# A change to a kernel

A Trainium2 kernel in Tile. Each change is traced through the code before it is run; then its result is given, and at the end why.

## The inputs

The reference program's inputs, by name, type and shape:

~~~text
x: float32 [64, 32, 256]
ctx_1024: float32 [64, 257, 256]
L0_xattn_Wq: float32 [256, 256]
L0_xattn_bq: float32 [256]
L0_xattn_Wk: float32 [256, 256]
L0_xattn_bk: float32 [256]
L0_xattn_Wv: float32 [256, 256]
L0_xattn_bv: float32 [256]
L0_xattn_Wo: float32 [256, 256]
L0_xattn_bo: float32 [256]
L0_attn_Wqkv: float32 [256, 768]
L0_attn_bqkv: float32 [768]
L0_attn_Wout: float32 [256, 256]
L0_attn_bout: float32 [256]
L0_attn_Wgate: float32 [256, 256]
L0_attn_bgate: float32 [256]
L0_attn_pos_bias: float32 [40, 16]
L0_ffn_w_gate: float32 [768, 256]
L0_ffn_w_up: float32 [768, 256]
L0_ffn_w_down: float32 [256, 768]
L1_xattn_Wq: float32 [256, 256]
L1_xattn_bq: float32 [256]
L1_xattn_Wk: float32 [256, 256]
L1_xattn_bk: float32 [256]
L1_xattn_Wv: float32 [256, 256]
L1_xattn_bv: float32 [256]
L1_xattn_Wo: float32 [256, 256]
L1_xattn_bo: float32 [256]
L1_attn_Wqkv: float32 [256, 768]
L1_attn_bqkv: float32 [768]
L1_attn_W1p: float32 [256, 64]
L1_attn_W2p: float32 [256, 64]
L1_attn_plucker_scale: float32 [16]
L1_attn_Wout: float32 [256, 256]
L1_attn_bout: float32 [256]
L1_ffn_w1_w: float32 [1024, 256]
L1_ffn_w1_s: float32 [1024]
L1_ffn_w2_w: float32 [1024, 256]
L1_ffn_w2_s: float32 [1024]
L1_ffn_h1_w: float32 [1024, 1024]
L1_ffn_h1_s: float32 [1024]
L1_ffn_h2_w: float32 [1024, 1024]
L1_ffn_h2_s: float32 [1024]
L1_ffn_w3_w: float32 [256, 1024]
L1_ffn_w3_s: float32 [256]
~~~

## The kernel

This version passes the check below. Parts that the changes do not touch are left out, as marked.

~~~python
from contextlib import ExitStack
import numpy as np
import concourse.bass as bass
import concourse.tile as tile
from concourse import bass_isa, mybir
from concourse._compat import with_exitstack
from concourse.masks import make_identity
F32 = mybir.dt.float32
F32R = mybir.dt.float32r
I32 = mybir.dt.int32
I16 = mybir.dt.int16
AF = mybir.ActivationFunctionType
# ... lines 13 to 15 left out
B, L, D, S = 64, 32, 256, 257
H, HD = 16, 16
NT = B * L
P = 128
NTILE = NT // P
NST = NTILE // 4
# ... lines 22 to 51 left out
def tile_perceiver(ctx: ExitStack, tc: tile.TileContext, d: dict, out: bass.AP):
    nc = tc.nc
    const = ctx.enter_context(tc.tile_pool(name="const", bufs=1))
    small = ctx.enter_context(tc.tile_pool(name="small", bufs=3))
# ... lines 56 to 65 left out
    def mm_bank(i):
        return bank("mm") if i % 2 == 0 or "sc" not in ps else bank("sc")
    x = const.tile([P, NTILE, D], F32, tag="x", name="x")
# ... lines 69 to 113 left out
    mask0 = bc(causal, 1, 32)
# ... lines 115 to 159 left out
            nc.tensor.matmul(
                pm, lhsT=w[:, k, c0 : c0 + P], rhs=src[:, k, :], start=(k == 0), stop=(k == 1)
            )
        return pm
    def proj_qk(pool, w, c0, src, bias, tag):
        o = pool.tile([P, 2, ST], F32, tag=tag, name=tag, bufs=2)
        for m in range(2):
            pm = proj_T(w, c0 + m * P, src, m)
            nc.scalar.activation(o[:, m, :], pm, AF.Identity, bias=col(bias, m))
        return o
    def row2(pool, name):
        r2 = pool.tile([P, 2, D], F32, tag=f"r_{name}", name="row2", bufs=1)
        nc.gpsimd.tensor_copy(r2, bc(row(name), 1, 2))
        return r2
    def proj_v(w, c0, src, r2, vz):
        pm = bank("mm")
        for i in range(2):
            for k in range(2):
                nc.tensor.matmul(
                    pm[:, i * D : (i + 1) * D],
                    lhsT=src[:, k, i * P : (i + 1) * P],
                    rhs=w[:, k, c0 : c0 + D],
                    start=(k == 0), stop=(k == 1),
                )
        nc.vector.tensor_tensor(
            vz.rearrange("p i q c e -> p (i q) c e")[:, :, 0:3:2, :],
            pm.rearrange("p (q c e) -> p q c e", c=2, e=HD),
            r2.rearrange("p i (q c e) -> p (i q) c e", c=2, e=HD),
            ALU.add,
        )
    def pair_scores(qT, kb, extra=None):
        if "sc2" in ps:
            sc = ps["sc2"].tile([P, 2, 512], F32, tag="sc2", name="sc2")
        else:
            sc = ps["s4"].tile([P, 4, 512], F32, tag="s4", name="s4")[:, 0:2]
        for i in range(2):
            c0 = i * 256
            if extra is not None:
                lT, jb = extra
                for b in range(4):
                    at = i * P + b * L
                    for r in range(2):
                        rs = slice(64 * r, 64 * r + 64)
                        nc.tensor.matmul(
                            sc[b * L : (b + 1) * L, r, c0 : c0 + 256],
                            lhsT=lT[rs, at : at + L],
                            rhs=jb[rs, 4 * i + b].rearrange("p h s -> p (h s)"),
                            start=True, stop=False,
                        )
            for m in range(2):
                for b in range(4):
                    at = i * P + b * L
                    for r in range(2):
                        rs = slice(64 * r, 64 * r + 64)
                        nc.tensor.matmul(
                            sc[b * L : (b + 1) * L, r, c0 + m * P : c0 + (m + 1) * P],
                            lhsT=qT[rs, m, at : at + L],
                            rhs=kb[rs, m, 4 * i + b].rearrange("p h s -> p (h s)"),
                            start=extra is None, stop=extra is None or m == 1,
                        )
        return sc
    def pair_exp(pool, sc, mask):
        sm = pair_masked(pool, sc, mask)
        pair_shift(sm)
        nc.scalar.activation(sm, sm, AF.Exp)
        return sm
    def pair_masked(pool, sc, mask, bufs=2):
        sm = pool.tile([P, 32, L], F32, tag="sm", name="sm", bufs=bufs)
        nc.vector.tensor_tensor(
            sm, sc.rearrange("p r (x s) -> p (r x) s", s=L), mask, ALU.add
# ... lines 230 to 245 stand in the diff
        pt = pool.tile([P, 32, L], F32, tag="pt", name="pt", bufs=1)
        nc.vector.transpose(
            pt.rearrange("p x l -> p (x l)"), pe.rearrange("p x l -> p (x l)")
        )
        return pt
    def pair_spread(pool, pt, b0=0, b1=4, pb=None):
        if pb is None:
            pb = pool.tile([P, 32, 4, L], F32, tag="pb", name="pb", bufs=2)
        for b in range(b0, b1):
            nc.scalar.activation(pb[:, :, b, :], pt, AF.Copy, scale=bmask[:, b : b + 1])
        return pb
    def pair_sums(pool, pb, vz, gate=None, tag="o"):
        po = bank(tag)
        for i2 in range(2):
            for m in range(2):
                for h2 in range(2):
                    for j in range(4):
                        h8 = 2 * j + h2
                        nc.tensor.matmul(
                            po[32 * j : 32 * j + 32, i2 * 256 + m * P : i2 * 256 + (m + 1) * P],
                            lhsT=vz[:, i2, 4 * m + j, h2 : h2 + 2, :].rearrange("p c e -> p (c e)"),
                            rhs=pb[:, (h8 // 4) * 16 + i2 * 8 + m * 4 + h8 % 4].rearrange(
                                "p b l -> p (b l)"
                            ),
                            start=(h2 == 0), stop=(h2 == 1),
                        )
        oT = pool.tile([P, 2, 2, P], F32, tag="oT2", name="oT2", bufs=2)
        if gate is None:
            nc.scalar.copy(oT, po.rearrange("p (i m n) -> p i m n", i=2, m=2))
        else:
            nc.vector.tensor_tensor(
                oT, po.rearrange("p (i m n) -> p i m n", i=2, m=2),
                gate.rearrange("p m (i n) -> p i m n", i=2), ALU.mult,
            )
        return oT
    def pair_out(n, oT, w, tag="o"):
        py = bank(tag)
        for i2 in range(2):
            for m in range(2):
                nc.tensor.matmul(
                    py[:, i2 * D : (i2 + 1) * D], lhsT=oT[:, i2, m, :], rhs=w[:, m, :],
                    start=(m == 0), stop=(m == 1),
                )
        xs = x[:, 2 * n : 2 * n + 2, :]
        nc.vector.tensor_tensor(xs, py.rearrange("p (i e) -> p i e", i=2), xs, ALU.add)
    def absmax(dst, src):
        nc.vector.tensor_reduce(dst, src, AX.X, ALU.max, apply_absolute_value=True)
    def normalized(pool, n, stats):
        mv, rstd = stats
        xns = []
        for i in range(2):
            xn = pool.tile([P, D], F32, tag="xn", name="xn", bufs=4)
            nc.vector.tensor_scalar(
                xn, x[:, 2 * n + i, :], mv[:, i, 0:1], rstd[:, i : i + 1],
                ALU.subtract, ALU.mult,
            )
            xns.append(xn)
        return xns
    def transposed(xns, dst, mx=None):
        pt = bank("mm")
        for k in range(2):
            for i in range(2):
                nc.tensor.transpose(
                    pt[:, k * 2 * P + i * P : k * 2 * P + (i + 1) * P],
                    xns[i][:, k * P : (k + 1) * P], ident,
                )
        nc.scalar.copy(dst, pt.rearrange("p (k n) -> p k n", k=2))
        if mx is not None:
            absmax(mx, pt)
    def norm_T(pool, n, dst, mx=None):
        transposed(normalized(pool, n, ln_stats(2 * n, 2, "pr")), dst, mx)
# ... lines 317 to 328 left out
    def queries_from(pool, pm, bias):
        q = pool.tile([P, 2, 2 * P], F32, tag="qT", name="qT", bufs=2)
        for m in range(2):
            nc.scalar.activation(q[:, m, :], pm[:, m], AF.Identity, bias=col(bias, m))
        return q
    def keys2(pool, w, c0, src, bias):
        pm = proj2(w, c0, src)
        kb = pool.tile([P, 2, 8, 4, L], F32, tag="kb", name="kb", bufs=2)
        bh = bias_of_head[bias]
        for m in range(2):
            for h in range(4):
                nc.scalar.activation(
                    kb[:, m, :, h, :], pm[:, m].rearrange("p (b l) -> p b l", l=L),
                    AF.Identity, bias=bh[:, m, h : h + 1], scale=h4[:, h : h + 1],
                )
        return kb
    def add_row2(n, name):
        xs = x[:, 2 * n : 2 * n + 2, :]
        nc.gpsimd.tensor_tensor(xs, xs, bc(row(name), 1, 2), ALU.add)
    def attend2(pool, n, qT, kb, vz, mask, w, gate=None):
        pe = pair_exp(pool, pair_scores(qT, kb), mask)
        yield
        pb = pair_spread(pool, pair_weights(pool, pe))
        yield
        oT = pair_sums(pool, pb, vz, gate)
        yield
        pair_out(n, oT, w)
    j_lines = const.tile([P, P], F32, tag="j_lines", name="j_lines")
    own_head = const.tile([P, 8], F32, tag="own_head", name="own_head")
    def lines_matrices(pool):
        last = pool.tile([96, 6], F32, tag="last6", name="last6")
        nc.vector.tensor_reduce(
            last, jmat.rearrange("p (h c) -> p c h", c=6), AX.X, ALU.add, apply_absolute_value=True
        )
        place = pool.tile([96, 6], F32, tag="place", name="place")
        for c in range(6):
            nc.vector.tensor_copy(place[:, c : c + 1], last[:, 5 - c : 6 - c])
        to = pool.tile([96, 2, 2, 4, 8], F32, tag="to", name="to")
        nc.gpsimd.memset(to, 0.0)
        hh = h16.rearrange("p (m r h) -> p m r h", m=2, r=2)
        for r in range(2):
            for m in range(2):
                nc.vector.tensor_tensor(
                    to[:, r, m, :, 0:6], bc(hh[:, m, r], 2, 6), bc(place, 1, 4), ALU.mult
                )
        to = to.rearrange("p r m h c -> p (r m h c)")
        among = pool.tile([96, 2, 4], F32, tag="among", name="among")
        nc.vector.tensor_tensor(among, hh[:, :, 0], hh[:, :, 1], ALU.add)
        js = pool.tile([96, 96], F32, tag="js", name="js")
        nc.vector.tensor_scalar(js, jmat, col("plk")[:96], None, ALU.mult)
        pm = bank("mm")
        nc.tensor.matmul(pm[:96, :P], lhsT=js, rhs=to, start=True, stop=True)
        nc.tensor.matmul(
            pm[:, P : P + 8], lhsT=to, rhs=among.rearrange("p m h -> p (m h)"),
            start=True, stop=True,
        )
        half = pool.tile([96, P], F32, tag="half", name="half")
        nc.vector.tensor_copy(half, pm[:96, :P])
        nc.vector.tensor_copy(own_head, pm[:, P : P + 8])
        pm = bank("mm")
        nc.tensor.matmul(pm[:, :P], lhsT=to, rhs=half, start=True, stop=True)
        nc.vector.tensor_copy(j_lines, pm[:, :P])
    def inverse_root(pool, y, v):
        shape = list(v.shape)
        bits = pool.tile(shape, I32, tag="ir_b", name="ir_b")
        nc.vector.tensor_scalar(bits, v.bitcast(I32), 1, None, ALU.arith_shift_right)
        nc.vector.tensor_scalar(
            y.bitcast(I32), bits, -1.0, float(0x5F3759DF), ALU.mult, ALU.add
        )
# ... lines 398 to 407 stand in the diff
            vz = pool.tile([P, 2, 8, 3, HD], F32, tag=f"vz{i}", name=f"vz{i}", bufs=1)
            nc.gpsimd.memset(vz, 0.0)
            vzs.append(vz)
        i = 0
        while True:
            yield vzs[i % n]
            i += 1
    NF = F0 // P
    upto_x1 = ExitStack()
    w_f0 = upto_x1.enter_context(tc.tile_pool(name="w_f0", bufs=1, side="right"))
    wupT = w_f0.tile([P, 2, F0], F32, tag="wupT", name="wupT")
    wgtT = w_f0.tile([P, 2, F0], F32, tag="wgtT", name="wgtT")
    wdnT = w_f0.tile([P, NF, D], F32, tag="wdnT", name="wdnT")
    f0_xT = w_f0.tile([P, NST, 2, ST], F32, tag="f0_xT", name="f0_xT")
    f0_mx = w_f0.tile([P, NTILE // 2], F32, tag="f0_mx", name="f0_mx")
    def dequantize(pool):
        for name, dst, no, ni in (
            ("f0_gt", wgtT, F0, D), ("f0_up", wupT, F0, D), ("f0_dn", wdnT, D, F0),
        ):
            a = no // P
            w = pool.tile([P, a, ni], F32, tag="w", name="w", bufs=1)
            nc.sync.dma_start(w, d[name].rearrange("(a p) i -> p a i", p=P))
            nb = a * ni // 32
            wb = w.rearrange("p a (n e) -> p (a n) e", e=32)
            yield
            s = pool.tile([P, nb], F32, tag="s", name="s", bufs=1)
            nc.vector.tensor_reduce(s, wb, AX.X, ALU.max, apply_absolute_value=True)
            nc.vector.tensor_scalar(s, s, 1.0 / 7.0, 1e-12, ALU.mult, ALU.max)
            rs = pool.tile([P, nb], F32, tag="rs", name="rs", bufs=1)
            nc.vector.reciprocal(rs, s)
            yield
            nc.vector.tensor_tensor(wb, wb, bc(rs, 2, 32), ALU.mult)
            nc.vector.tensor_scalar(w, w, MAGIC, MAGIC, ALU.add, ALU.subtract)
            yield
            nc.vector.tensor_tensor(wb, wb, bc(s, 2, 32), ALU.mult)
            flat = dst.rearrange("p k n -> p (k n)")
            blocks = [(k, j) for k in range(ni // P) for j in range(a)]
            for n0 in range(0, len(blocks), 4):
                yield
                pt = bank("mm")
                for n, (k, j) in enumerate(blocks[n0 : n0 + 4]):
                    nc.tensor.transpose(
                        pt[:, n * P : (n + 1) * P], w[:, j, k * P : (k + 1) * P], ident
                    )
                nc.scalar.copy(flat[:, n0 * P : (n0 + 4) * P], pt)
    with (
        ExitStack() as psx,
        tc.tile_pool(name="w_l0", bufs=1) as wp,
        tc.tile_pool(name="l0", bufs=1) as pool,
    ):
        psum_plan(psx, mm=3, o=1, sc2=2)
        NP2 = NTILE // 2
        c_view = d["ctx32T"].rearrange("(k p) n -> p k n", p=P)
        cTs = {}
        def load_c(n):
            if n < NP2:
                cTs[n] = wp.tile([P, 2, 2 * P], F32, tag="cT", name="cT", bufs=3)
                nc.sync.dma_start(cTs[n], c_view[:, :, n * 2 * P : (n + 1) * 2 * P])
        x0_wq = load_w(wp, "x0_wq", D)
        load_c(0)
        x0_wk = load_w(wp, "x0_wk", D)
        x0_wv = load_w(wp, "x0_wv", D)
        load_x(1)
        load_c(1)
        x0_wo = load_w(wp, "x0_wo", D)
        load_x(2)
        load_c(2)
        load_x(3)
        a0_wqkv = load_w(wp, "a0_wqkv", 3 * D)
# ... lines 477 to 485 left out
        def pair_x0(n):
# ... lines 487 to 489 left out
            vz = next(vzs)
# ... lines 491 to 495 left out
            yield
            yield from attend2(pool, n, qT, kb, vz, mask0, x0_wo)
        def pair_a0(n):
# ... lines 499 to 501 left out
            vz = next(vzs)
# ... lines 503 to 512 left out
            yield
            yield from attend2(pool, n, qT, kb, vz, posb2, a0_wo, gate)
# ... lines 515 to 519 left out
        def go(i):
            if 0 <= i < len(gens):
                next(gens[i], None)
        go(0)
        for s in range(len(gens) + 3):
# ... lines 525 to 532 left out
            if s > 0:
                next(dequantizing, None)
                next(dequantizing, None)
        for _ in dequantizing:
# ... lines 537 to 545 left out
    last_c = const.tile([P, 2, B], F32, tag="last_c", name="last_c")
    ctx_v = d["ctxT"].rearrange("(k p) b s -> p k b s", p=P)
    for k in range(2):
        for b in range(0, B, 16):
# ... lines 550 to 578 left out
    with tc.tile_pool(name="f0", bufs=1, reuse_waits="tile") as pool:
        def scale_of(mx, tag, pre=None):
            m1 = small.tile([P, 1], F32, tag="m1", name="m1")
            nc.vector.tensor_reduce(m1, mx, AX.X, ALU.max)
# ... lines 583 to 599 left out
        NC = 2 * NF
# ... lines 601 to 604 left out
        def project(w, t, c, mx):
# ... lines 606 to 615 left out
            absmax(mx[:, c : c + 1], pm)
        mx = small.tile([P, NC], F32, tag="mx_g", name="mx", bufs=1)
        for c in range(NC):
            project(wgtT, g, c, mx)
            or_bits(weights_of(wck_pool, "wck", 3, *chunks[c]))
        checkp.close()
        sg, rg = scale_of(mx, "g")
        mxu = small.tile([P, NC], F32, tag="mx_u", name="mx", bufs=1)
        mxh = small.tile([P, NC], F32, tag="mx_h", name="mx", bufs=1)
# ... lines 625 to 635 left out
        mx = small.tile([P, NC], F32, tag="mx_o", name="mx", bufs=1)
        for c in range(NC):
# ... lines 638 to 641 left out
            absmax(mx[:, c : c + 1], um)
        shu = small.tile([P, 1], F32, tag="shu", name="shu", bufs=1)
        nc.vector.tensor_tensor(shu, sh, su, ALU.mult)
        so, ro = scale_of(mx, "o", shu)
# ... lines 646 to 677 left out
        tc.tile_pool(name="x1", bufs=1, reuse_waits="tile") as pool,
        tc.tile_pool(name="x1_dram", bufs=1, space=bass.MemoryType.DRAM) as dram,
    ):
# ... lines 681 to 687 left out
        def load_ctx(b2):
            if b2 < B // 2:
# ... lines 690 to 692 left out
        last_v = dram.tile([B, D], F32, tag="last_v", name="last_v")
        def last_values():
            pm = bank("mm")
            for k in range(2):
                nc.tensor.matmul(
                    pm[:B, :D], lhsT=last_c[:, k, :], rhs=x1_wv[:, k, :],
                    start=(k == 0), stop=(k == 1),
                )
            v = pool.tile([B, D], F32, tag="v_last", name="v_last")
            nc.vector.tensor_tensor(v, pm[:B, :D], row("x1_bv")[:B], ALU.add)
            nc.sync.dma_start(last_v, v)
        bs = [{} for _ in range(B)]
        ts = [{} for _ in range(NTILE)]
# ... lines 706 to 752 left out
        def scores(b):
            w = bs[b]
            qb, kb = ts[b // 4]["qb"], w["kb"]
            sc = ps["s4"].tile([P, 4, 512], F32, tag="s4", name="s4")
            for m in range(2):
                for r in range(4):
                    rs = slice(32 * r, 32 * r + 32)
                    nc.tensor.matmul(
                        sc[64 * m : 64 * m + 64, r, :S],
# ... lines 762 to 766 left out
            nc.vector.tensor_reduce(nm, sc[:, :, :S], AX.X, ALU.max, negate=True)
            w.update(sc=sc, nm=nm)
            w["pe"] = pool.tile([P, 4, S], F32, tag="pe", name="pe", bufs=2)
            w["sums"] = small.tile([P, 4], F32, tag="sums4", name="sums", bufs=3)
        def exps(b, r0, r1):
            w = bs[b]
            for r in range(r0, r1):
                nc.scalar.activation(
                    w["pe"][:, r, :], w["sc"][:, r, :S], AF.Exp, bias=w["nm"][:, r : r + 1],
                    accum_out=w["sums"][:, r : r + 1],
                )
        def weights(b):
            w = bs[b]
            pe, t, j = w["pe"], b // 4, b % 4
            rec = small.tile([P, 4], F32, tag="rec4", name="rec", bufs=3)
            nc.vector.reciprocal(rec, w["sums"])
            for r in range(4):
                nc.vector.tensor_scalar(
                    pe[:, r, :SK], pe[:, r, :SK], rec[:, r : r + 1], None, ALU.mult
# ... lines 786 to 789 left out
            for q in range(4):
                of = slice(q * L, (q + 1) * L)
                nc.gpsimd.tensor_tensor(
                    x4[j * L : (j + 1) * L, q // 2, :, q % 2], pe[of, :, SK], rec[of], ALU.mult
# ... lines 794 to 809 left out
        def weigh(b):
            t, j = b // 4, b % 4
            if j == 0:
                ts[t]["po"] = bank("o")
            po, vb, pT = ts[t]["po"], bs[b]["vb"], bs[b]["pT"]
            for m in range(2):
                for c in range(2):
                    for r in range(4):
                        nc.tensor.matmul(
                            po[32 * r : 32 * r + 32, j * P + m * 64 : j * P + (m + 1) * 64],
                            lhsT=vb[:, c, m * P + 32 * r : m * P + 32 * r + 32],
                            rhs=pT[:, c, r, m * 64 : (m + 1) * 64],
                            start=(c == 0), stop=(c == 1),
                        )
# ... lines 824 to 858 left out
        def close_out(t):
            py = bank("mm")
            for k in range(2):
                nc.tensor.matmul(
                    py[:, :D], lhsT=ts[t]["oT"][:, k, :], rhs=x1_wo[:, k, :],
                    start=(k == 0), stop=(k == 1),
                )
            nc.vector.tensor_tensor(x[:, t, :], py[:, :D], x[:, t, :], ALU.add)
        raws = {}
        def last_weights(i):
            if i < len(chunks):
                raws[i] = weights_of(pool, "raw", 2, *chunks[i])
            if i > 2 * NF:
                name, k, _ = chunks[i - 1]
                or_bits(raws[i - 1])
                if name in ("f1_w1", "f1_w2"):
                    if k == 0:
                        f1_first[name] = w_f1a.tile([P, 2, F1], F32R, tag=name, name=name)
                    nc.scalar.copy(f1_first[name][:, k, :], raws[i - 1])
            if i == len(chunks):
                all_bits()
        for b2 in range(3):
            load_ctx(b2)
        stats_of(0)
        normalize(0)
        inputs(0)
        queries(0)
        spread2(0)
        keys_m(0, 0)
        keys_m(0, 1)
        values(0)
        last_values()
        vzs = value_tiles(pool, 2)
        NP = 2 * H
        NP2 = NTILE // 2
        lns = []
        for i in range(2):
            ln = pool.tile([P, 2, H, 8], F32, tag=f"ln{i}", name=f"ln{i}")
            nc.gpsimd.memset(ln, 0.0)
            lns.append(ln)
        r2 = row2(pool, "a1_bv")
        jobs = [{} for _ in range(NP2)]
        def a1_stats(n):
            jobs[n]["stats"] = ln_stats(2 * n, 2, "pr")
        def a1_normalize(n):
            w = jobs[n]
            w["xns"] = normalized(pool, n, w["stats"])
            add_row2(n, "a1_bo")
            w["xT"] = pool.tile([P, 2, 2 * P], F32, tag="xT2", name="xT2", bufs=1)
        def points(n):
            w = jobs[n]
            p1 = pool.tile([P, 2, 2, 2, 16], F32, tag="p1", name="p1")
            p2 = pool.tile([P, 2, 2, 2, 16], F32, tag="p2", name="p2")
            pm = bank("mm")
            for i in range(2):
                for k in range(2):
                    nc.tensor.matmul(
                        pm[:, i * P : (i + 1) * P], lhsT=w["xT"][:, k, i * P : (i + 1) * P],
                        rhs=a1_wp[:, k, :], start=(k == 0), stop=(k == 1),
                    )
            pv = pm[:, : 2 * P].rearrange("p (i q m r c) -> p q i r m c", i=2, q=2, m=2, r=2)
            for q, pq in ((0, p1), (1, p2)):
                for i in range(2):
                    nc.scalar.copy(pq[:, i], pv[:, q, i])
            w["points"] = p1, p2
        def lines(n):
            w = jobs[n]
            p1, p2 = w["points"]
            a = p1.rearrange("p i r m (h c) -> p (i r m h) c", c=4)
            b = p2.rearrange("p i r m (h c) -> p (i r m h) c", c=4)
            w["ln"] = lns[n % 2]
            lv = w["ln"].rearrange("p i h c -> p (i h) c")[:, :, 0:6]
            tmp = pool.tile([P, NP, 6], F32, tag="lt", name="lt")
            c0 = 0
            for f in range(3):
                m = 3 - f
                fa = a[:, :, f : f + 1].to_broadcast([P, NP, m])
                fb = b[:, :, f : f + 1].to_broadcast([P, NP, m])
                sl = slice(c0, c0 + m)
# ... lines 938 to 943 stand in the diff
            nc.vector.tensor_reduce(w["ss"], tmp, AX.X, ALU.add)
        def unit_lines(n):
            w = jobs[n]
# ... lines 947 to 953 stand in the diff
            w = jobs[n]
            pt = bank("mm")
            for i in range(2):
                nc.tensor.transpose(
                    pt[:, i * P : (i + 1) * P], w["ln"][:, i].rearrange("p h c -> p (h c)"), ident
                )
            w["lT"] = pool.tile([P, 2 * P], F32, tag="lT", name="lT", bufs=1)
            nc.scalar.copy(w["lT"], pt[:, : 2 * P])
        def lines_J(n):
            w = jobs[n]
            pj = bank("mm")
            nc.tensor.matmul(pj[:, : 2 * P], lhsT=j_lines, rhs=w["lT"], start=True, stop=True)
            w["jT"] = pool.tile([P, 2 * P], F32, tag="jT", name="jT", bufs=1)
            nc.scalar.copy(w["jT"], pj[:, : 2 * P])
        def by_column(on_dve, dst, src, scale):
            if on_dve:
                nc.vector.tensor_scalar(dst, src, scale, None, ALU.mult)
            else:
                nc.scalar.activation(dst, src, AF.Copy, scale=scale)
        def spread_J(n, h0, h1, dve=()):
            w = jobs[n]
            if h0 == 0:
                w["jb"] = pool.tile([P, 8, 8, L], F32, tag="jb", name="jb", bufs=1)
            for h in range(h0, h1):
                by_column(
                    h in dve, w["jb"][:, :, h, :], w["jT"].rearrange("p (b l) -> p b l", b=8),
                    own_head[:, h : h + 1],
                )
        def a1_keys(n, m):
            w = jobs[n]
            if m == 0:
                w["kb"] = pool.tile([P, 2, 8, 4, L], F32, tag="kb2", name="kb2", bufs=1)
            pm = bank("mm")
            for k in range(2):
                nc.tensor.matmul(
                    pm[:, : 2 * P], lhsT=a1_wqkv[:, k, D + m * P : D + (m + 1) * P],
                    rhs=w["xT"][:, k, :], start=(k == 0), stop=(k == 1),
                )
            for h in range(4):
                nc.scalar.activation(
                    w["kb"][:, m, :, h, :], pm[:, : 2 * P].rearrange("p (b l) -> p b l", l=L),
                    AF.Identity, bias=bias_of_head["a1_bk"][:, m, h : h + 1], scale=h4[:, h : h + 1],
                )
        def a1_queries(n):
            w = jobs[n]
            w["qT"] = queries_from(pool, proj2(a1_wqkv, 0, w["xT"]), "a1_bq")
        def a1_values(n):
            w = jobs[n]
            w["vz"] = next(vzs)
            proj_v(a1_wqkv, 2 * D, w["xT"], r2, w["vz"])
# ... lines 1004 to 1010 stand in the diff
                w["pb"] = pool.tile([P, 32, 4, L], F32, tag="pb", name="pb", bufs=1)
            for b in range(b0, b1):
                by_column(b in dve, w["pb"][:, :, b, :], w["pt"], bmask[:, b : b + 1])
        firsts = {}
        def first_xT(n, i):
            if i == 0:
                firsts[n] = ln_stats(2 * n, 2, "pr")
            elif i == 1:
                firsts[n] = normalized(pool, n, firsts[n])
            else:
                xT = pool.tile([P, 2, 2 * P], F32, tag="xT", name="xT", bufs=1)
# ... lines 1022 to 1061 stand in the diff
                spread_J(n, 4 * (k - 6), 4 * (k - 5))
            elif k == 9:
                nc.scalar.activation(jobs[n]["pe"], jobs[n]["pe"], AF.Exp)
            elif k in (12, 13):
                a1_spread(n, 2 * (k - 12), 2 * (k - 11))
        with tc.manual_schedule(engines={nc.tensor.engine, nc.vector.engine, nc.scalar.engine, nc.gpsimd.engine}):
            for f in range(B):
                n1 = f // 8 + 1
                late = [(f - 12) // 8 - 1, (f - 12) % 8 + 8]
                early = [(f - 12) // 8, (f - 12) % 8]
                steps = [(n, k) for n, k in (late, early) if 0 <= n < NP2]
                swap = f % 8 == 5 and 0 <= (f - 13) // 8 - 1
                if not swap:
                    scores(f)
                if f >= 2:
                    weigh(f - 2)
                if swap:
                    scores(f)
                for n, k in steps:
                    if k == 1:
# ... lines 1082 to 1098 stand in the diff
                    turn(f - 1)
                for n, k in steps:
                    on_pe(n, k)
                if f >= 6 and f % 4 == 2:
                    close_turn((f - 6) // 4)
                if f >= 7 and f % 4 == 3:
                    close_out((f - 7) // 4)
                if n1 < NTILE // 2:
                    if f % 8 == 0:
                        stats_of(n1)
                    elif f % 8 == 3:
                        normalize(n1)
                    elif f % 8 == 4:
                        inputs(n1)
                    elif f % 8 == 5:
                        queries(n1)
                if f % 4 == 2 and f // 4 + 1 < NTILE:
                    spread2(f // 4 + 1)
                if 2 * NF + f <= len(chunks):
                    last_weights(2 * NF + f)
# ... lines 1119 to 1165 stand in the diff
    ps4.close()
    MF = F1 // P
    out_v = out.rearrange("(t p) e -> p t e", p=P)
    lost2 = small.tile([P, 1], F32, tag="lost2", name="lost2", bufs=1)
    nc.gpsimd.partition_all_reduce(lost2, lost1, P, bass_isa.ReduceOp.max)
    flag = small.tile([P, 1], I32, tag="flag", name="flag", bufs=1)
    nc.vector.tensor_scalar(flag, lost2, 0.0, None, ALU.is_gt)
    upto_f1.close()
    general = nc.values_load(flag[0:1, 0:1], min_val=0, max_val=1)
    def add_out(pool, t, po):
        y = pool.tile([P, D], F32, tag="y", name="y", bufs=2)
        nc.vector.tensor_tensor(y, po[:, :D], w3_s, ALU.mult)
        nc.vector.tensor_tensor(y, y, x[:, t, :], ALU.add)
        nc.sync.dma_start(out_v[:, t, :], y)
    def feed_forward_exact(ctx):
        psum_plan(ctx, tr=2, mm=4, o=2)
        wp = ctx.enter_context(tc.tile_pool(name="w_f1", bufs=1))
        pool = ctx.enter_context(tc.tile_pool(name="f1", bufs=1))
        w = dict(f1_first)
        for name, kt, n in F1_W[2:]:
            w[name] = wp.tile([P, kt, n], F32R, tag=name, name=name)
            v = d[name].rearrange("(k p) n -> p k n", p=P)
            step = F1 // n
            for k in range(0, kt, step):
                c = pool.tile([P, step, n], F32, tag="raw", name="raw", bufs=2)
                nc.sync.dma_start(c, v[:, k : k + step, :])
                nc.any.tensor_copy(w[name][:, k : k + step, :], c)
        def mm2(pm, w, k0, c0, hl, n, kt):
            for k in range(kt):
                for part in range(2):
                    nc.tensor.matmul(
                        pm, lhsT=w[:, k, c0 : c0 + P], rhs=hl[k][:, part, :],
                        start=(k == 0 and part == 0), stop=(k == kt - 1 and part == 1),
                    )
        def split(src, dst):
            nc.vector.tensor_copy(dst[:, 0, :], src)
            nc.vector.tensor_tensor(dst[:, 1, :], src, dst[:, 0, :].bitcast(F32), ALU.subtract)
        def parts():
            return pool.tile([P, 2, ST], F32R, tag="hl", name="hl", bufs=15)
        def input_of(st):
            mv, rstd = ln_stats(4 * st, 4, "st")
            xns = []
            for i in range(4):
                xn = pool.tile([P, D], F32, tag="xn", name="xn", bufs=4)
                nc.vector.tensor_scalar(
                    xn, x[:, 4 * st + i, :], mv[:, i, 0:1], rstd[:, i : i + 1],
                    ALU.subtract, ALU.mult,
                )
                xns.append(xn)
            xT = []
            for k in range(2):
                pt = bank("tr")
                for i in range(4):
                    nc.tensor.transpose(
                        pt[:, i * P : (i + 1) * P], xns[i][:, k * P : (k + 1) * P], ident
                    )
                hl = pool.tile([P, 2, ST], F32R, tag="xT", name="xT", bufs=2)
                parts_of(hl, pt)
                xT.append(hl)
            return xT
        xT = [first_x[:, k] for k in range(2)]
        for st in range(NST):
            if st > 0:
                xT = input_of(st)
            h = []
            for m in range(MF):
                pa = bank("mm")
                mm2(pa, w["f1_w1"], 0, m * P, xT, ST, 2)
                pb = bank("mm")
                mm2(pb, w["f1_w2"], 0, m * P, xT, ST, 2)
# ... lines 1236 to 1243 left out
            for name, sc in (("f1_h1", "h1_s"), ("f1_h2", "h2_s")):
                hn = []
                for m in range(MF):
# ... lines 1247 to 1249 left out
                    nc.scalar.activation(g, pm, AF.Gelu, scale=col(sc, m))
# ... lines 1251 to 1254 left out
            for i in range(4):
                po = bank("o")
                for k in range(MF):
                    for part in range(2):
                        nc.tensor.matmul(
                            po[:, :D], lhsT=h[k][:, part, i * P : (i + 1) * P],
                            rhs=w["f1_w3"][:, k, :],
                            start=(k == 0 and part == 0), stop=(k == MF - 1 and part == 1),
                        )
                add_out(pool, 4 * st + i, po)
    def feed_forward(ctx):
        psum_plan(ctx, tr=2, mm=2, sc=2, o=2)
# ... lines 1267 to 1269 left out
        for st in range(NST):
# ... lines 1271 to 1281 left out
            for name, sc in (("f1_h1", "h1_s"), ("f1_h2", "h2_s")):
                hn = pool.tile([P, MF, ST], F32, tag="h", name="h", bufs=2)
                for m in range(MF):
# ... lines 1285 to 1290 left out
                    nc.scalar.activation(hn[:, m, :], pm, AF.Gelu, scale=col(sc, m))
# ... lines 1292 to 1320 left out
    x1, a1, f1 = (lambda n: a["L1_xattn_" + n]), (lambda n: a["L1_attn_" + n]), (lambda n: a["L1_ffn_" + n])
# ... lines 1322 to 1356 left out
def kernel(**inputs):
    import concourse.bacc as _bacc
    from concourse.bass_utils import run_bass_kernel_spmd as _run
# ... lines 1360 to 1371 left out
    return np.asarray(r.results[0]["out_0_dram"]).reshape(B, L, D)
~~~

## The check

Each version is built for the chip and then run in the instruction-level simulator with its race detector on. The run must end, and the outputs must be finite and agree with the reference within bounds. A version can fail by a data race, a semaphore race, a deadlock, NaN or inf, wrong values, a read of memory that it has not written, or a refusal by the build. The simulator fills memory that was never written with NaN and refuses most reads of bytes that still belong to an earlier tile. Tile gives a tile its slot at its first write; tiles of one tag take their slots in the order in which the code first writes them, while other ready work may be reordered; a deadlock over slots is found when the kernel is built. The race detector takes semaphore waits and drains, with what follows from them, as order. Queue order serves between TensorE's matmuls and transposes, except in the row-tile case below; on another engine it does not order a compute instruction's write after an earlier compute instruction's read, whatever the distance. It also counts as data races, when nothing orders them, two engines on one PSUM bank and 32-partition quadrant, reads included; two matmuls from different row tiles of one tiling mode into one bank and quadrant; and two Pool instructions in which different Q7 cores both read or both write the same 16 partitions, the cores being counted from each operand's start partition. A wait on an engine's compute instruction covers its earlier compute instructions. Most reads of SBUF or PSUM bytes last written under another tensor's name are refused, padding included.

## Change 1, to the kernel above

~~~diff
--- before.py
+++ after.py
@@ -230,16 +230,25 @@
         )
         return sm
     def pair_shift(sm):
+        mx = pair_max(sm)
+        pair_less(sm, mx)
+    def pair_max(sm):
         mx = small.tile([P, 32], F32, tag="mx", name="mx")
         nc.vector.tensor_reduce(mx, sm, AX.X, ALU.max)
+        return mx
+    def pair_less(sm, mx):
         nc.vector.tensor_tensor(sm, sm, bc(mx, 2, L), ALU.subtract)
     def pair_weights(pool, pe):
         return pair_turn(pool, pair_scaled(pe))
     def pair_scaled(pe):
+        return pair_times(pe, pair_rec(pe))
+    def pair_rec(pe):
         sums = small.tile([P, 32], F32, tag="sums", name="sums")
         nc.vector.tensor_reduce(sums, pe, AX.X, ALU.add)
         rec = small.tile([P, 32], F32, tag="rec2", name="rec2")
         nc.vector.reciprocal(rec, sums)
+        return rec
+    def pair_times(pe, rec):
         nc.vector.tensor_tensor(pe, pe, bc(rec, 2, L), ALU.mult)
         return pe
     def pair_turn(pool, pe):
@@ -398,10 +407,12 @@
         t = pool.tile(shape, F32, tag="ir_t", name="ir_t")
         h = pool.tile(shape, F32, tag="ir_h", name="ir_h")
         nc.vector.tensor_scalar(h, v, -0.5, None, ALU.mult)
-        for _ in range(3):
+        for i in range(3):
             nc.vector.tensor_tensor(t, y, y, ALU.mult)
             nc.vector.tensor_tensor(t, t, h, ALU.mult)
             nc.vector.scalar_tensor_tensor(y, t, 1.5, y, ALU.add, ALU.mult)
+            if i == 0:
+                yield
     def value_tiles(pool, n):
         vzs = []
         for i in range(n):
@@ -938,6 +949,7 @@
                 nc.vector.tensor_tensor(lv[:, :, sl], b[:, :, f + 1 : 4], fa, ALU.mult)
                 nc.vector.tensor_tensor(tmp[:, :, sl], a[:, :, f + 1 : 4], fb, ALU.mult)
                 c0 += m
+            yield
             nc.vector.tensor_tensor(lv, lv, tmp, ALU.subtract)
             nc.vector.tensor_tensor(tmp, lv, lv, ALU.mult)
             w["ss"] = pool.tile([P, NP], F32, tag="ss", name="ss", bufs=1)
@@ -947,7 +959,7 @@
             ss = w["ss"]
             nc.vector.tensor_scalar(ss, ss, 1e-24, None, ALU.max)
             rn = pool.tile([P, NP], F32, tag="rn", name="rn", bufs=1)
-            inverse_root(pool, rn, ss)
+            yield from inverse_root(pool, rn, ss)
             lv = w["ln"].rearrange("p i h c -> p (i h) c")[:, :, 0:6]
             nc.vector.tensor_tensor(lv, lv, bc(rn, 2, 6), ALU.mult)
         def lines_T(n):
@@ -1004,7 +1016,7 @@
         def a1_scores(n):
             w = jobs[n]
             sc = pair_scores(w["qT"], w["kb"], (w["lT"], w["jb"]))
-            w["pe"] = pair_masked(pool, sc, mask0, bufs=1)
+            w["pe"] = pair_masked(pool, sc, mask0)
         def a1_spread(n, b0, b1, dve=()):
             w = jobs[n]
             if b0 == 0:
@@ -1022,40 +1034,51 @@
                 transposed(firsts[n], xT)
                 for k in range(2):
                     parts_of(first_x[:, k, :, n * 2 * P : (n + 1) * 2 * P], xT[:, k, :])
-        def on_pe(n, k):
+        def on_pe(n, k, part=None):
             w = jobs[n]
             if k == 1:
                 transposed(w["xns"], w["xT"])
             elif k == 2:
-                points(n)
-                a1_keys(n, 0)
+                if part in (None, 0):
+                    points(n)
+                if part in (None, 1):
+                    a1_keys(n, 0)
             elif k == 3:
                 a1_keys(n, 1)
             elif k == 4:
                 a1_queries(n)
             elif k == 5:
-                lines_T(n)
-                a1_values(n)
-                lines_J(n)
+                if part in (None, 1):
+                    lines_T(n)
+                if part in (None, 0):
+                    a1_values(n)
+                if part in (None, 1):
+                    lines_J(n)
             elif k == 8:
                 a1_scores(n)
             elif k == 14:
                 w["oT"] = pair_sums(pool, w["pb"], w["vz"], tag="mm")
             elif k == 15:
                 pair_out(n, w["oT"], a1_wo, tag="mm")
-        def on_dve(n, k):
+        def on_dve(n, k, part):
             w = jobs[n]
-            if k == 0:
+            if k == 0 and part == 0:
                 a1_stats(n)
-            elif k == 3:
-                lines(n)
-            elif k == 4:
-                unit_lines(n)
+            elif k in (3, 4):
+                if part == 0:
+                    w["gen"] = lines(n) if k == 3 else unit_lines(n)
+                next(w["gen"], None)
             elif k == 9:
-                pair_shift(w["pe"])
+                if part == 0:
+                    w["mx"] = pair_max(w["pe"])
+                else:
+                    pair_less(w["pe"], w["mx"])
             elif k == 10:
-                pair_scaled(w["pe"])
-            elif k == 11:
+                if part == 0:
+                    w["rec"] = pair_rec(w["pe"])
+                else:
+                    pair_times(w["pe"], w["rec"])
+            elif k == 11 and part == 0:
                 w["pt"] = pair_turn(pool, w["pe"])
         def on_act(n, k):
             if k in (6, 7):
@@ -1082,17 +1105,21 @@
                         a1_normalize(n)
                 if f >= 5 and f % 4 == 1:
                     close_sums((f - 5) // 4)
-                exps(f, 0, 1)
+                if f < 12:
+                    exps(f, 0, 1)
                 if f + 1 < B:
                     keys_m(f + 1, 0)
                     keys_m(f + 1, 1)
                     if f % 2 == 1:
                         load_ctx((f + 5) // 2)
-                exps(f, 1, 4)
+                exps(f, 1 if f < 12 else 0, 4)
                 if f % 4 == 1:
                     last_row(f // 4)
                 if f >= 1:
                     weights(f - 1)
+                for n, k in steps:
+                    if f < B - 1:
+                        on_dve(n, k, 0)
                 if f + 1 < B:
                     values(f + 1)
                 if f >= 1:
@@ -1119,47 +1146,62 @@
                 if f in (41, 42, 43, 49, 50, 51):
                     first_xT((f - 41) // 8, (f - 41) % 8)
                 for n, k in steps:
-                    on_dve(n, k)
+                    if f < B - 2:
+                        on_dve(n, k, 1)
                 for n, k in steps:
                     on_act(n, k)
+            weigh(B - 2)
+            on_pe(6, 4)
+            on_dve(5, 10, 1)
             weights(B - 1)
-            weigh(B - 2)
+            on_pe(6, 5, 0)
             turn(B - 1)
-            on_pe(6, 4)
-            on_dve(6, 4)
-            on_act(5, 12)
+            on_dve(5, 11, 0)
             weigh(B - 1)
             close_sums(NTILE - 1)
-            on_pe(6, 5)
+            on_act(5, 12)
+            on_dve(6, 3, 0)
             close_turn(NTILE - 1)
+            on_dve(6, 3, 1)
+            close_out(NTILE - 1)
+            on_dve(7, 0, 0)
+            on_dve(6, 4, 0)
+            a1_normalize(7)
+            on_dve(6, 4, 1)
+            on_pe(7, 1)
+            on_pe(6, 5, 1)
             on_act(5, 13)
-            close_out(NTILE - 1)
-            on_dve(7, 0)
+            on_pe(7, 2, 0)
+            on_pe(5, 14)
             spread_J(6, 0, 8, dve=(0, 2, 4, 5, 6, 7))
-            a1_normalize(7)
-            on_pe(5, 14)
-            on_pe(7, 1)
+            on_dve(7, 3, 0)
+            on_dve(7, 3, 1)
+            on_pe(7, 4)
             on_pe(6, 8)
-            on_pe(7, 2)
-            on_dve(6, 9)
+            on_dve(7, 4, 0)
+            on_dve(7, 4, 1)
+            on_pe(7, 2, 1)
             on_pe(7, 3)
+            on_pe(7, 5, 0)
+            on_dve(6, 9, 0)
+            on_dve(6, 9, 1)
+            on_pe(7, 5, 1)
             on_act(6, 9)
             on_pe(5, 15)
-            on_dve(7, 3)
-            on_dve(7, 4)
-            on_pe(7, 4)
-            on_dve(6, 10)
-            on_pe(7, 5)
             spread_J(7, 0, 8, dve=(0, 2, 4, 5, 6, 7))
-            on_dve(6, 11)
-            a1_spread(6, 0, 4, dve=(1, 3))
+            on_dve(6, 10, 0)
             on_pe(7, 8)
-            on_dve(7, 9)
+            on_dve(6, 10, 1)
+            on_dve(7, 9, 0)
+            on_dve(7, 9, 1)
+            on_act(7, 9)
+            on_dve(6, 11, 0)
+            a1_spread(6, 0, 4, dve=(1,))
+            on_dve(7, 10, 0)
+            on_dve(7, 10, 1)
             on_pe(6, 14)
-            on_act(7, 9)
-            on_dve(7, 10)
+            on_dve(7, 11, 0)
             on_pe(6, 15)
-            on_dve(7, 11)
             a1_spread(7, 0, 4, dve=(0, 2, 3))
             on_pe(7, 14)
             on_pe(7, 15)
~~~

### Trace

1. Hunks, in order.
 - `pair_shift` splits into `pair_max`/`pair_less`, and `pair_scaled` into `pair_rec`/`pair_times`. Tags `mx`, `sums`, `rec2` stay in `small`.
 - `inverse_root` becomes a generator with one `yield`, after Newton step i == 0 (tags `ir_b`, `ir_t`, `ir_h`, and `y`).
 - `lines` yields after its f loop. `unit_lines` uses `yield from`.
 - `a1_scores` drops `bufs=1`, so tag `sm` in pool `x1` has two slots.
 - `on_pe` gains `part` for k = 2 and 5, and `on_dve` gains `part`.
 - Main loop: `exps(f, 0, 1)` only for f < 12, else all four after the keys. `on_dve` part 0 follows `weights(f - 1)`, and part 1 stands at the old place.
 - The tail after the loop is reordered. It touches `mm`, `o` and `s4` banks and tags `xT2`, `kb2`, `qT`, `lT`, `jT`, `jb`, `pt`, `pb`, `ln0/1`, `vz0/1`.

2. Helper splits. `pair_shift` calls `pair_max` then `pair_less`, the old two instructions. `pair_scaled` evaluates `pair_rec(pe)` and then `pair_times`, which returns `pe`, so `pair_weights` still receives a tile. `pair_exp` in the first phase is unchanged in effect.

3. Generators. Does every body run to its end? `w["gen"] = lines(n) if k == 3 else unit_lines(n)`, then `next(w["gen"], None)` in both parts. For `lines`, the first next writes `lv` and `tmp` for f = 0, 1, 2; the second subtracts, squares and writes `w["ss"]`. For `unit_lines`, the first next runs the clamp, `bits`, the seed, `h` and Newton step 0. The second runs steps 1 and 2, leaves `inverse_root` and scales `lv`. One yield each and two nexts each: complete. A plain call to `inverse_root` elsewhere would now emit nothing. The only printed caller is the changed one; lines such as those of `ln_stats` are left out, so none can be judged.

4. Loop, part 0 moved ahead of `on_pe`. Does it read anything its own iteration produces later?
 - k = 0: n = 5 is at f = 52 and reads x tiles 10 and 11. `close_out(11)` is issued at f = 51. Closed.
 - k = 3: `points` is k = 2, one trip earlier. k = 4: `ss` comes from part 1 of k = 3, one trip earlier.
 - k = 9: `pe` comes from k = 8 one trip earlier. `on_act(n, 9)` remains after part 1.
 - k = 10: the Exp was at the end of the preceding trip. k = 11 follows part 1 of k = 10.
 - k = 5 on PE needs `unit_lines` finished, which is part 1 of the preceding trip.

5. Cut-off trips. Part 0 runs for f <= 62, part 1 for f <= 61.
 - f = 61: steps (5, 9), (6, 1), both parts run.
 - f = 62: (5, 10), (6, 2). `pair_rec` runs; `pair_times` is skipped and is supplied by the tail's `on_dve(5, 10, 1)`.
 - f = 63: (5, 11), (6, 3). Both are skipped and supplied by `on_dve(5, 11, 0)`, `on_dve(6, 3, 0)` and `on_dve(6, 3, 1)`. `on_pe(6, 3)` still writes the second half of kb inside the loop.
 No job is lost or doubled.

6. `exps` for f >= 12. Could delaying r = 0 block PE? The key matmuls for f + 1 write `mm` banks and do not need `exps(f)`. `on_pe(n, 8)`, which takes an `s4` tile, comes after all four exps in code. Therefore the old `sc` has all its readers issued before the next `s4` tile is written. `pe` gets its first write from r = 0 as before.

7. Deadlock question. The engines in `manual_schedule` follow code order. A cycle needs a tile whose first write stands in code before the last access of the tile it must displace. Tail, tag by tag:
 - `xT2` (1 slot): xT(6) is last read by `on_pe(6, 5, 0)`, `a1_values`. xT(7) is first written at `on_pe(7, 1)`, later; the earlier `tile()` call in `a1_normalize(7)` takes no slot.
 - `kb2`: kb(6) is last read by `on_pe(6, 8)`; kb(7) is written from `on_pe(7, 2, 1)`, later.
 - `qT` (2 slots): `on_pe(7, 4)` now precedes `on_pe(6, 8)`. Live are qT(6) and qT(7); qT(5) was last read at f = 60. Two fit.
 - `p1`, `p2`: `lines(6)` reads them in part 0, before `on_pe(7, 2, 0)`.
 - `lT`, `jb`: read by `on_pe(6, 8)`, rewritten by `on_pe(7, 5, 1)` and `spread_J(7, ...)`, both later. `jT(6)` is read by `spread_J(6, 0, 8)` before jT(7).
 - `lt`, `ss`, `rn`, `ir_*`: all uses by 6 end at `on_dve(6, 4, 1)`, before `on_dve(7, 3, 0)`.
 - `pt`: pt(5) is read by `on_act(5, 12)` and `(5, 13)`, before `on_dve(6, 11, 0)`. pt(6) is read by `a1_spread(6, ...)`, before `on_dve(7, 11, 0)`.
 - `pb`: pb(5) ends at `on_pe(5, 14)`, pb(6) at `on_pe(6, 14)`; each successor is written afterwards.

8. `sm` is the sharp case. `on_pe(7, 8)` writes sm(7) before `on_dve(6, 10, 1)` and `on_dve(6, 11, 0)` use sm(6). With one slot the Vector queue would wait on itself. With the default `bufs=2`, sm(7) takes the slot of sm(5), last read by `on_dve(5, 11, 0)`. Closed.

9. Persistent tiles. `vz`: two in rotation, so `on_pe(7, 5, 0)` overwrites the one pair 5 used; its reader `on_pe(5, 14)` is earlier. Pair 6 overwrites that of pair 4, read at f = 58. `ln0` and `ln1`: `lines(7)` writes `lns[1]`, whose last reader was `lines_T(5)`. `lines_T(6)` at `on_pe(6, 5, 1)` follows `on_dve(6, 4, 1)`, and `lines_T(7)` follows `on_dve(7, 4, 1)`.

10. Values in the tail. `weigh(62)` uses `turn(62)`, issued at f = 63, so moving it ahead of `weights(63)` is sound. `weights(63)`, `turn(63)`, `weigh(63)`, `close_sums`, `close_turn`, `close_out(15)` keep their order. `on_dve(7, 0, 0)` reads x tiles 14 and 15 after `close_out(15)`. `on_act(5, 12)` follows `on_dve(5, 11, 0)`. `on_pe(6, 8)` has qT, kb, lT and a full jb from `spread_J(6, 0, 8)`. `on_pe(7, 8)` has the same for 7. `on_act(7, 9)` follows both parts of (7, 9). `a1_spread(6, ...)` covers b = 0..3, one on Vector and three on Scalar.

11. PSUM. Each printed `mm` tile is evacuated straight after its matmuls in code, so reordering whole helpers adds no long-lived bank. `po` of t = 15 lives from `weigh(60)` to `close_sums`, and pair sums use tag `mm`. The Trainium skill warns that two engines in one bank and quadrant collide. Here every evacuation depends on the matmuls of the same tile, and the bank is reused only after its release, both waits being Tile's.

12. Legality and space. No new operand form appears: `by_column` on Vector and Scalar existed, and GpSimd gets no PSUM operand. `sm` grows by 32 * 32 * 4 = 4096 bytes per partition in `x1`. The Trainium skill puts usable SBUF at about 208 KiB per partition. The weight and key tiles of that phase are in left-out lines, so the total cannot be formed and 4 KiB is small.

13. Weighing. No printed line gives an unordered access, a missing job or a slot inversion. The riskiest new access is sm(7) written while sm(6) is live, closed by `w["pe"] = pair_masked(pool, sc, mask0)` with two slots. What remains is the unseen space total and any unseen caller of `inverse_root`. The forecast is a pass.

Verdict before the run: it passes the check (chance of passing: 84 in 100).

### Result

The version passed the check.

## Why change 1 passed

A near version deadlocked:

~~~text
DeadlockException: Deadlock detected!
Tile kb2_10217 (needed by I-10221, InstActivation from kernel.py::1005) is waiting for a slot of tag 'kb2' (without tag= or offset=, a tile's tag is its name) of pool 'x1' (bufs=1); all of that tag's slots are held by kb2_9974.
Tile mm_10287 (needed by I-10288, InstMatmult from kernel.py::330) is waiting for a slot of tag 'mm' (without tag= or offset=, a tile's tag is its name) of pool 'ps_mm' (bufs=3); all of that tag's slots are held by mm_10218, mm_10225, mm_10260.
If the tiles on a line above must be live at the same time, raise bufs= for their tag or give some of them another tag.
  line 1408, in kernel: with tile.TileContext(nc) as tc:
~~~

From that version to this one:

~~~diff
--- before.py
+++ after.py
@@ -1017,5 +1017,5 @@
             w = jobs[n]
             sc = pair_scores(w["qT"], w["kb"], (w["lT"], w["jb"]))
-            w["pe"] = pair_masked(pool, sc, mask0, bufs=1)
+            w["pe"] = pair_masked(pool, sc, mask0)
         def a1_spread(n, b0, b1, dve=()):
             w = jobs[n]
@@ -1040,6 +1040,8 @@
                 transposed(w["xns"], w["xT"])
             elif k == 2:
-                points(n)
-                a1_keys(n, 0)
+                if part in (None, 0):
+                    points(n)
+                if part in (None, 1):
+                    a1_keys(n, 0)
             elif k == 3:
                 a1_keys(n, 1)
@@ -1170,7 +1172,6 @@
             on_pe(6, 5, 1)
             on_act(5, 13)
-            on_pe(7, 2)
+            on_pe(7, 2, 0)
             on_pe(5, 14)
-            on_pe(7, 3)
             spread_J(6, 0, 8, dve=(0, 2, 4, 5, 6, 7))
             on_dve(7, 3, 0)
@@ -1180,4 +1181,6 @@
             on_dve(7, 4, 0)
             on_dve(7, 4, 1)
+            on_pe(7, 2, 1)
+            on_pe(7, 3)
             on_pe(7, 5, 0)
             on_dve(6, 9, 0)
~~~

The pass hangs most easily on the one-slot tag `kb2`. kb(6) is last read by `on_pe(6, 8)`, and kb(7) is first written by the activations of `a1_keys(7, 0)`. Here `on_pe(7, 2, 0)` emits only `points(7)`. `on_pe(7, 2, 1)` and `on_pe(7, 3)` stand after `on_pe(6, 8)`, so kb(6) has its last reader in code before its slot is wanted.

In the near version whole `on_pe(7, 2)` and `on_pe(7, 3)` stood before `on_pe(6, 8)`. The message names the result: the activation I-10221 waits for the `kb2` slot that kb2_9974 holds. Scalar stops, so neither the `mm` banks of the key matmuls nor that of `on_pe(5, 14)`, whose `nc.scalar.copy` is queued behind, are emptied. The matmul I-10288, likely in `proj2` of `on_pe(7, 4)`, waits for a fourth bank. Under `manual_schedule` TensorE cannot reach `on_pe(6, 8)`, which would free kb(6). The message gives the slot waits; the code gives the order that closes the cycle.

The second slot of `sm`, from `pair_masked(pool, sc, mask0)`, is needed too: sm(7) is written before `on_dve(6, 10, 1)` and `on_dve(6, 11, 0)` use sm(6). The order change alone with `bufs=1` is not run.

On a chip. No chip run of this version is shown, and a pass in the simulator leaves that open.

The trace in hindsight. The forecast was right. Step 7 decided it: "kb(7) is written from `on_pe(7, 2, 1)`, later", and its recounted tags hold. Step 8 found the `sm` need correctly.

Step 11 fails as an inference: "so reordering whole helpers adds no long-lived bank". The near run shows mm_10218, mm_10225 and mm_10260 all held, because an evacuation can itself wait for a `kb2` slot or be queued on Scalar behind one that does. In this version the order in step 7 prevents that, not the closeness of the copy.

The trips f = 51, 52, 58, 60 and 61 to 63, and the 4096 bytes, recount correctly. Steps 3 and 12 left open an unseen caller of `inverse_root` and the space total; the pass settles both for the check. Step 13 named `sm` as riskiest, whereas the message of the near version names `kb2` and `mm`.

To carry over. When a hand-ordered tail moves a helper earlier, check for each one-slot tag that the old tile's last reader stands before the new tile's first write, and include the PSUM banks whose evacuation writes that new tile or is queued behind that write.
